# A change to a kernel

A Trainium2 kernel in raw Bass. Each change is traced through the code before it is run; then its result is given, and at the end why.

## The inputs

From the reference program:

~~~python
kernel_name = 'mk_gnn_preln_d1_gnn_r8_5a9f36'
_drawn_inputs = setup_inputs
def setup_inputs(seed: int=0):
    np.random.seed(seed)
    _w = jnp.asarray
    def _rec_inputs():
        import jax
        import jax.numpy as jnp
        _gk = jax.random.key(seed)
        x = -0.000202 + 1 * jax.random.normal(jax.random.fold_in(_gk, 1), (6250, 64), jnp.float32)
        src = jax.random.randint(jax.random.fold_in(_gk, 2), (200000,), 0, 6250, jnp.int32)
        dst = jax.random.randint(jax.random.fold_in(_gk, 3), (200000,), 0, 6250, jnp.int32)
        _o = jnp.argsort(dst, stable=True)
        src = src[_o]
        dst = dst[_o]
        return (x, src, dst)
    x, src, dst = _rec_inputs()
    def _L0_gnn_setup():
        import jax, jax.numpy as jnp
        import numpy as np
        N_NODES = 12500
        N_EDGES = 200000
        D = 64
        def _ngcf_conv(x, W1, W2, src, dst, n_nodes):
            ones = jnp.ones(src.shape[0], dtype=x.dtype)
            deg_out = jnp.clip(jax.ops.segment_sum(ones, src, num_segments=n_nodes), 1.0)
            deg_in = jnp.clip(jax.ops.segment_sum(ones, dst, num_segments=n_nodes), 1.0)
            norm = jax.lax.rsqrt(deg_out[src] * deg_in[dst])
            h_src = x[src]
            h_dst = x[dst]
            msg = (h_src @ W1 + h_src * h_dst @ W2) * norm[:, None]
            agg = jax.ops.segment_sum(msg, dst, num_segments=n_nodes)
            return x @ W1 + agg
        key = jax.random.key(seed)
        ks = jax.random.split(key, 8)
        s = 1.0 / np.sqrt(D)
        return {'x': jax.random.normal(ks[0], (N_NODES, D), dtype=jnp.float32), 'edge_src': jax.random.randint(ks[1], (N_EDGES,), 0, N_NODES, dtype=jnp.int32), 'edge_dst': jax.random.randint(ks[2], (N_EDGES,), 0, N_NODES, dtype=jnp.int32), 'W1_1': jax.random.normal(ks[3], (D, D), dtype=jnp.float32) * s, 'W2_1': jax.random.normal(ks[4], (D, D), dtype=jnp.float32) * s, 'W1_2': jax.random.normal(ks[5], (D, D), dtype=jnp.float32) * s, 'W2_2': jax.random.normal(ks[6], (D, D), dtype=jnp.float32) * s}
    _L0_gnn_all = _L0_gnn_setup()
    _L0_gnn_in = {k: v for k, v in _L0_gnn_all.items() if k in ('W1_1', 'W2_1', 'W1_2', 'W2_2')}
    del _L0_gnn_all
    return {'x': x, 'src': src, 'dst': dst, 'L0_gnn_W1_1': _L0_gnn_in['W1_1'], 'L0_gnn_W2_1': _L0_gnn_in['W2_1'], 'L0_gnn_W1_2': _L0_gnn_in['W1_2'], 'L0_gnn_W2_2': _L0_gnn_in['W2_2']}
def setup_inputs(seed=0):
    import zlib
    import numpy as np
    out = dict(_drawn_inputs(seed))
    spreads = {}
    factors = {}
    for name, (base, spread) in spreads.items():
        noise = np.random.default_rng([zlib.crc32(name.encode()), seed]).standard_normal(out[name].shape)
        drawn = base * np.exp(spread * noise) if base else spread * noise
        out[name] = jnp.asarray(drawn.astype(out[name].dtype))
    for name, factor in factors.items():
        out[name] = (out[name] * factor).astype(out[name].dtype)
    return out
~~~

## The kernel

This version passes the check below. Parts that the changes do not touch are left out, as marked.

~~~python
from contextlib import ExitStack
import concourse.bass as bass
from concourse import mybir
from concourse.alu_op_type import AluOpType as ALU
ACT = mybir.ActivationFunctionType
DT = mybir.dt
F32, I32, U32, I16, U16, U8 = DT.float32, DT.int32, DT.uint32, DT.int16, DT.uint16, DT.uint8
BF16, E4, E5, F32R = DT.bfloat16, DT.float8e4, DT.float8e5, DT.float32r
X_AXIS = mybir.AxisListType.X
N = 6250
E = 200000
D = 64
P = 128
NT = 49
NPAD = NT * P
EPS = 1e-5
HEAD = 522
NHEAD = 3 * P
EROWS = HEAD * (NHEAD + 2)
EPAIRS = HEAD * NHEAD + 2 * P
FAR = 8191
TILES = 25
WIN = P + 1
EC = 1566
EDGE_CUTS = (0, 254, 582, 910, 1238, 1566)
NB = 13
BLOCK_TILES = [[0]] + [[2 * n - 1, 2 * n] for n in range(1, NB)]
BLOCK_NODES = [[NT - 1]] + [list(range(4 * (n - 1), 4 * n)) for n in range(1, NB)]
TILE_ID = [TILES - 1] + list(range(TILES - 1))
GROUPS = [P // 2] + [P] * (TILES - 1)
NARROW = [*range(24), NT - 1]
WIDE = range(24, 48)
PAIRS = [*range(18, 32, 4), *range(32, 48, 2)]
CHUNK = 7
PLAN = "MBMMBMBL" "MPBMPBPPBMPBMPBL" "MPBPPBMPBMPBMPBE"
FIRST_PLAN = "MBMBMBML" "MBMBMBML" "MBMMML" + "P" * 12 + "E"
WIDE_BY_DVE = (1, 2, 4, 5, 7, 8, 10)
WIDEN_AT = ((6, 3), (8, 4), (9, 5), (10, 6), (12, 7), (14, 8), (17, 9), (18, 10), (19, 11))
L1_ORDER = list(range(NB))
L2_ORDER = [11, 12] + list(range(1, 11)) + [0]
PER_BANK = 10
LAG = 10
CHECK = 1563
def slot(t):
    return t if t == NT - 1 else (t & ~3) + 2 * (t & 1) + ((t >> 1) & 1)
def x2_slot(t):
    return 0 if t == NT - 1 else t + 1
def column(hi):
    if hi == NT - 1:
        return hi
    return (hi & ~15) + 4 * (hi & 3) + ((hi >> 2) & 3)
class Line:
    def __init__(self, sem):
        self.sem, self.count, self.steps, self.seen = sem, 0, [], {}
        self.fast = None
    def after(self, *marks):
        for sem, value in marks:
            if self.seen.get(sem.name, 0) < value:
                self.seen[sem.name] = value
                self.steps.append(lambda e, s=sem, v=value: e.wait_ge(s, v))
    def do(self, fn):
        self.count += 1
        self.steps.append(lambda e: fn(e).then_inc(self.sem, 1))
        return (self.sem, self.count)
    def plain(self, fn):
        self.steps.append(fn)
    def dma(self, chan, fn):
        chan.count += 16
        self.steps.append(lambda e: fn(e).then_inc(chan.sem, 16))
        return (chan.sem, chan.count)
    def begin_general(self):
        self.fast, self.steps = self.steps, []
    def run(self, e, flag, flag_mark):
        for step in self.fast:
            step(e)
        e.wait_ge(*flag_mark)
        general = e.value_load(flag, min_val=0, max_val=1)
        with e.If(general):
            for step in self.steps:
                step(e)
def alternate(*parts):
    parts = list(parts)
    while parts:
        parts = [p for p in parts if next(p, parts) is not parts]
class Chan:
    def __init__(self, sem):
        self.sem, self.count = sem, 0
def ngcf_program(nc, x, srcp, headp, dstp, pairs, w11, w21, w12, w22, out):
    ctx = ExitStack()
    sb = lambda name, shape, dt: ctx.enter_context(nc.sbuf_tensor(name, shape, dt))
    sem = lambda name: ctx.enter_context(nc.semaphore(name))
    chan = lambda name: Chan(sem(name))
    spill = nc.dram_tensor("spill", [NB - 3, P, NT * 512], U8).ap()
    keep = nc.dram_tensor("keep", [P, TILES * WIN], I16).ap()
    spill0 = nc.dram_tensor("spill0", [P, NT * P], U8).ap()
    table = [nc.dram_tensor(f"table{i}", [NPAD, D], F32).ap() for i in range(2)]
    PE, DVE, AC, PO, SP = (Line(sem("s_" + n)) for n in ("pe", "dve", "act", "pool", "sp"))
# ... lines 98 to 120 left out
    WA = [sb(f"WA_{i}", [P, D], F32) for i in range(2)]
    WB = [sb(f"WB_{i}", [P, D], F32) for i in range(2)]
    WQ = [sb(f"WQ_{i}", [P, 2 * D], F32) for i in range(2)]
# ... lines 124 to 134 left out
    small = sb("small", [P, 11, NT], F32)
    chk = sb("chk", [P, 32], F32)
    onef = sb("onef", [P, 1], F32)
    flag = sb("flag", [1, 1], I32)
    def cut(t, start, nbytes, dt, p=P):
        return t[0:p, start:start + nbytes].bitcast(dt)
    def over(name, at, n):
        return nc.alloc_sbuf_tensor_at(name, [P, n], F32R, offset=at)[:, :]
    ABYTES = NT * 512
# ... lines 144 to 154 left out
    CODE_AT = {0: (code, 0), 2: (zone, 0)}
    def code_buffer(s):
        t, o = CODE_AT.get(s, (code, 23040 * ((s - 1) % 2)))
        return (cut(t, o, 16384 if s else 8192, U32).rearrange("p (g j) -> p g j", j=32),
                cut(t, o + (16384 if s else 8192), 6656 if s else 3328, U32).rearrange("p (g j) -> p g j", j=13))
    hv = hh.rearrange("p (t d) -> p t d", d=D)
    x1bytes = X1[:, :]
    S = x1bytes[:, 0:4 * EC].bitcast(I32)
    EDGE_MAX = max(b - a for a, b in zip(EDGE_CUTS, EDGE_CUTS[1:]))
# ... lines 164 to 168 left out
    UV = [xrb[:, 2048 * i:2048 * (i + 1)].bitcast(F32) for i in range(2)]
    T = xrb[:, 4096:6144].bitcast(F32)
# ... lines 171 to 183 left out
    pbb = [ctx.enter_context(nc.psum_tensor(f"pbb{i}", [P, 2, 512], F32)) for i in range(2)]
    pb = [pbb[i // 2][:, i % 2, :] for i in range(4)]
    acc = [ctx.enter_context(nc.psum_tensor(f"acc{i}", [P, 512], F32)) for i in range(2)]
    pq = ctx.enter_context(nc.psum_tensor("pq", [P, 512], F32))
    pk = ctx.enter_context(nc.psum_tensor("pk", [P, 512], F32))
# ... lines 189 to 214 left out
        DVE.do(lambda e, t=t: e.memset(t[0:64, 64:128], 0.0))
# ... lines 216 to 220 left out
    for i in range(3):
        w = EDGE_CUTS[i + 1] - EDGE_CUTS[i]
        v_tail = DVE.do(lambda e, i=i, w=w: e.memset(ecode[i % 2][:, 25 * w:25 * w + 8], 0))
    v_chk = DVE.do(lambda e: e.memset(chk[:, :], 0.0))
    DVE.after(p_g2)
    DVE.do(lambda e: e.tensor_scalar(nb1[:, :], g2[:, :], -1.0, 0.5, op0=ALU.mult, op1=ALU.add))
    DVE.after(m_h)
    v_head = DVE.do(lambda e: e.tensor_scalar(headf[:, :], headi[:, :], -1.0, -0.5, op0=ALU.mult, op1=ALU.add))
    v_bias = DVE.do(lambda e: e.tensor_scalar(rb[:, :], g2[:, :], 2.0, None, op0=ALU.add))
    a_beyond, t_found, a_blk, v_base = {}, [], [], []
    def compare_heads(c):
        AC.after(v_head, p_first)
        a_beyond[c] = AC.do(lambda e: e.activation(beyond[:, c, :], first_node, ACT.Sign, bias=headf[:, c:c + 1]))
    def find_blocks():
        PE.after(*a_beyond.values(), v_ones)
        for s in range(TILES):
            t = TILE_ID[s]
            for c in range(3):
                m = PE.do(lambda e, s=s, t=t, c=c: e.matmul(pk[:, 448 + s:449 + s], beyond[:, c, P * t:P * t + P], ones[:, :],
                                                            start=(c == 0), stop=(c == 2)))
        t_found.append(m)
        AC.after(m, v_hb)
        a_blk.append(AC.do(lambda e: e.activation(blk[:, :], pk[:, 448:448 + TILES], ACT.Relu, bias=hbias[:, 0:1], scale=0.5)))
    def block_bases():
        DVE.after(a_blk[0])
        v_base.append(DVE.do(lambda e: e.tensor_scalar(base[:, :], blk[:, :], float(HEAD), HEAD / 2.0, op0=ALU.mult, op1=ALU.add)))
    ch_l2 = [chan(f"d_l2_{i}") for i in range(2)]
    ch_el = [chan(f"d_el_{i}") for i in range(4)]
    dst_rows = dstp.rearrange("(r q) -> r q", q=HEAD)
    a_sign, a_off, a_rr, v_krow, t_tr = {}, {}, {}, {}, {}
    m_l2, m_el = {}, {}
    def gather_block(s):
        PO.after(a_blk[0])
        if s >= 2:
            PO.after(a_sign[s - 2])
        m_l2[s] = PO.dma(ch_l2[s % 2], lambda e: e.indirect_dma_start(
            l2ring[:, s % 2, :], None, dst_rows, bass.IndirectOffsetOnAxis(ap=blk[:, s:s + 1], axis=0)))
    def count_block(s):
        AC.after(m_l2[s], v_bias)
        a_sign[s] = AC.do(lambda e: e.activation(l2ring[:, s % 2, :], l2ring[:, s % 2, :], ACT.Sign, bias=nb1[:, s:s + 1],
                                                 accum_out=acc2[:, s:s + 1]))
        AC.after(a_sign[s], v_base[0])
        a_off[s] = AC.do(lambda e: e.activation(off[:, s:s + 1], acc2[:, s:s + 1], ACT.Identity,
                                                bias=base[:, s:s + 1], scale=-0.5))
    def gather_edges(s):
        PO.after(a_off[s])
        if s >= 4:
            PO.after(v_krow[s - 4])
        m_el[s] = PO.dma(ch_el[s % 4], lambda e: e.indirect_dma_start(
            elring[:, s % 4, :, :].rearrange("p w c -> p (w c)"), None, pairs,
            bass.IndirectOffsetOnAxis(ap=off[:, s:s + 1], axis=0)))
    def rel(s):
        AC.after(m_el[s])
        if s >= 2:
            AC.after(v_krow[s - 2])
        a_rr[s] = AC.do(lambda e: e.activation(rring[:, s % 2, :], elring[:, s % 4, :, 1], ACT.Relu,
                                               bias=rb[:, s:s + 1], scale=-1.0))
    def key_rows(s):
        DVE.after(a_rr[s])
        if s >= 4:
            DVE.after(t_tr[s - 4], m_keep[s - 4])
        v_krow[s] = DVE.do(lambda e: e.scalar_tensor_tensor(krow[:, s % 4, :], rring[:, s % 2, :], -8192.0,
                                                            elring[:, s % 4, :, 0], op0=ALU.mult, op1=ALU.add))
        SP.after(v_krow[s])
        m_keep[s] = SP.dma(ch_keep[s % 4], lambda e: e.dma_start(keep[:, WIN * s:WIN * (s + 1)], krow[:, s % 4, :]))
    ch_keep = [chan(f"d_keep{i}") for i in range(4)]
    m_keep = {}
    v_key, v_mask, t_din, v_din, v_rin = {}, {}, {}, {}, {}
    def key_bank(n):
        return pq if n == 1 else pk
    def key_transpose(n):
        PE.after(p_ident)
        if n >= 2:
            PE.after(v_din[0 if n == 2 else n - 1])
        for i, s in enumerate(BLOCK_TILES[n]):
            PE.after(v_krow[s])
            t_tr[s] = PE.do(lambda e, i=i, s=s: e.transpose(
                key_bank(n)[:, 64 * i:64 * i + 64].bitcast(BF16), krow[:, s % 4, 0:P].bitcast(BF16), identb[:, :]))
    def block_keys(n):
        return K16[:, n % 4, 0:sum(GROUPS[s] for s in BLOCK_TILES[n])]
    def key_store(n):
        keys = block_keys(n)
        w = keys.shape[-1]
        DVE.after(t_tr[BLOCK_TILES[n][-1]])
        if n >= 4:
            DVE.after(v_prep[n - 4])
        if n >= 1:
            DVE.after(v_mask[n - 1])
        v_key[n] = DVE.do(lambda e: e.tensor_scalar(keys, key_bank(n)[:, 0:w // 2].bitcast(I16), 16384.0, None, op0=ALU.add))
        DVE.after(v_key[n])
        if n >= 2:
            DVE.after(t_din[n - 2])
        m = mask[:, n % 2, 0:2 * w].rearrange("p (g r) -> p g r", r=2)
        bit = m[:, :, 1].bitcast(I16)
        v_bit = DVE.do(lambda e: e.tensor_single_scalar(bit, keys, 0x2000, op=ALU.bitwise_and))
        DVE.do(lambda e: e.tensor_single_scalar(m[:, :, 0], keys, 8192.0, op=ALU.is_lt))
        DVE.after(v_bit)
        v_mask[n] = DVE.do(lambda e: e.tensor_single_scalar(m[:, :, 1], bit, 8192.0, op=ALU.is_equal))
    def in_degrees(n):
        PE.after(v_mask[n])
        for i, t in enumerate(BLOCK_NODES[n]):
            t_din[n] = PE.do(lambda e, i=i, t=t: e.matmul(
                key_bank(n)[:, 256 + t:257 + t], mask[:, n % 2, P * i:P * i + P], ones[:, :], start=True, stop=True))
    def in_clip(n):
        t0, t1 = BLOCK_NODES[n][0], BLOCK_NODES[n][-1] + 1
        DVE.after(t_din[n])
        v_din[n] = DVE.do(lambda e: e.tensor_single_scalar(din[:, t0:t1], key_bank(n)[:, 256 + t0:256 + t1], 1.0, op=ALU.max))
    def in_scale_a(n):
        if n not in v_din:
            in_clip(n)
        in_root(n)
    def in_root(n):
        root(din, v_din[n], BLOCK_NODES[n][0], BLOCK_NODES[n][-1] + 1)
    def in_scale_steps(n):
        t0, t1 = BLOCK_NODES[n][0], BLOCK_NODES[n][-1] + 1
        yield from inverse_steps(din, rin, t0, t1)
        v_rin[n] = v_inv[0]
    def in_scale_b(n):
        alternate(in_scale_steps(n))
    v_ecode, t_hist = {}, {}
    v_field, v_scale, v_value, v_elow, a_last, a_value = {}, {}, {}, {}, {}, {}
    AND, SHL, SHR = ALU.bitwise_and, ALU.logical_shift_left, ALU.logical_shift_right
    def edge_temp(i):
        w = EDGE_CUTS[i + 1] - EDGE_CUTS[i]
        m, mh, h, sg, dg, r, value = (t[:, 0:w] for t in edge_temps[:7])
        pair = lambda k: cut(code, 4 * EDGE_MAX * k, 8 * w, U32).rearrange("p (h c) -> p h c", h=2)
        return m, mh, h, sg, dg, r, value, pair(7 + 2 * (i % 2)), pair(11)
    def edge_fields(i):
# ... lines 349 to 359 left out
        DVE.after(mg)
        v_scale[i] = DVE.do(lambda e: e.scalar_tensor_tensor(mh, mh, 127.0 * 2 ** 23, sg, op0=ALU.add, op1=ALU.add))
    def edge_powers(i):
        m, mh, h, sg, dg, r, value, y, _ = edge_temp(i)
        AC.after(v_field[i], v_hb)
        if i >= 2:
            AC.after(v_elow[i - 2], t_hist[i - 2])
        if i:
            AC.after(a_last[i - 1])
        mr = AC.do(lambda e: e.activation(r, m, ACT.Identity, bias=hbias[:, 2:3], scale=-1.0))
        AC.do(lambda e: e.activation(y[:, 1, :], m.bitcast(F32), ACT.Copy, scale=2.0 ** 95))
        AC.after(mr)
        AC.do(lambda e: e.activation(y[:, 0, :], r.bitcast(F32), ACT.Copy))
        a_last[i] = AC.do(lambda e: e.activation(edge_words(i)[1][:, :, 8], h, ACT.Relu, bias=hbias[:, 3:4], scale=32.0))
    def edge_values(i):
        m, mh, h, sg, dg, r, value, y, yv = edge_temp(i)
        DVE.after(v_scale[i])
        if i:
            DVE.after(a_value[i - 1])
        v_value[i] = DVE.do(lambda e: e.scalar_tensor_tensor(value.bitcast(F32), dg, -3.0, mh.bitcast(F32), op0=ALU.add, op1=ALU.mult))
        AC.after(v_value[i])
        if i:
            AC.after(v_ecode[i - 1])
        for k, sign in enumerate((-1.0, 1.0)):
            a_value[i] = AC.do(lambda e, k=k, sign=sign: e.activation(yv[:, k, :], value.bitcast(F32), ACT.Relu, scale=sign))
    def edge_low(i):
        y = edge_temp(i)[7]
        DVE.after(a_last[i])
        if i >= 2:
            DVE.after(t_hist[i - 2])
        lo = edge_words(i)[0]
        for j in range(8):
            op, k = (SHL, 5 - j) if j <= 5 else (SHR, j - 5)
            v_elow[i] = DVE.do(lambda e, j=j, op=op, k=k: e.tensor_scalar(
                lo[:, :, j:16:8].rearrange("p c h -> p h c"), y, k, 0x20202020, op0=op, op1=AND))
    def edge_high(i):
        yv = edge_temp(i)[8]
        DVE.after(a_value[i])
        hi = edge_words(i)[1]
        for j in range(4):
            op, k = (SHL, 5 - 2 * j) if j <= 2 else (SHR, 1)
            v_ecode[i] = DVE.do(lambda e, j=j, op=op, k=k: e.tensor_scalar(
                hi[:, :, j:8:4].rearrange("p c h -> p h c"), yv, k, 0x60606060, op0=op, op1=AND))
    def edge_words(i):
        w = EDGE_CUTS[i + 1] - EDGE_CUTS[i]
        return (ecode[i % 2][:, 0:16 * w].rearrange("p (c j) -> p c j", j=16),
                ecode[i % 2][:, 16 * w:25 * w].rearrange("p (c j) -> p c j", j=9))
    def edge_matmuls(i):
        w = EDGE_CUTS[i + 1] - EDGE_CUTS[i]
        lo, hi = edge_words(i)[0], ecode[i % 2][:, 16 * w:25 * w + 8]
        PE.after(v_ecode[i], v_tail, a_last[i])
        for c in range(w):
            f = lambda e, c=c: e.matmul(pb[0][0:64, 0:64], lo[:, c, :].bitcast(E5), hi[:, 9 * c:9 * c + 16].bitcast(E5),
                                        start=(i == c == 0), stop=(EDGE_CUTS[i] + c == EC - 1))
            if c == w - 1:
                t_hist[i] = PE.do(f)
            else:
                PE.plain(f)
    dout, din, rout, rin, t_a, t_b, t_c, mean, var, rstd, rslot = (small[:, i, :] for i in range(11))
    a_root = [None]
    def root(src, mark, t0=0, t1=NT):
        AC.after(mark)
        if v_inv[0]:
            AC.after(v_inv[0])
        a_root[0] = AC.do(lambda e: e.activation(t_a[:, t0:t1], src[:, t0:t1], ACT.Sqrt))
    v_inv = [None]
    def inverse_steps(src, dst, t0=0, t1=NT):
        a, b, c, s_, d = (t[:, t0:t1] for t in (t_a, t_b, t_c, src, dst))
        DVE.after(a_root[0])
        if v_inv[0]:
            DVE.after(v_inv[0])
        m = DVE.do(lambda e: e.reciprocal(b, a))
        yield
        DVE.after(m)
        m = DVE.do(lambda e: e.tensor_mul(c, b, b))
        yield
        DVE.after(m)
        m = DVE.do(lambda e: e.scalar_tensor_tensor(c, c, -0.5, s_, op0=ALU.mult, op1=ALU.mult))
        yield
        DVE.after(m)
        v_inv[0] = DVE.do(lambda e: e.scalar_tensor_tensor(d, c, 1.5, b, op0=ALU.add, op1=ALU.mult))
    def inverse(src, dst, t0=0, t1=NT):
        alternate(inverse_steps(src, dst, t0, t1))
        return v_inv[0]
    def rsqrt(src, dst, mark):
        root(src, mark)
        return inverse(src, dst)
    a_hist = []
    v_digits = []
    total = pk[:, 384:384 + NT]
    def out_histogram():
        AC.after(t_hist[len(EDGE_CUTS) - 2])
        a_hist.append(AC.do(lambda e: e.activation(hist, pb[0][0:64, 0:33], ACT.Copy, scale=16384.0)))
    def out_digits():
        DVE.after(*a_hist)
        for u in range(2):
            for t in range(3):
                DVE.do(lambda e, t=t, u=u: e.tensor_scalar(
                    digit[:, u, 16 * t:16 * t + 16].rearrange("p (k b s) -> p k s b", k=2, b=4),
                    hist[:, 0:32].rearrange("p (k s u b) -> p u k s b", k=2, s=2, u=2)[:, u], 16 - 8 * t, 255, op0=SHR, op1=AND))
            m = DVE.do(lambda e, u=u: e.tensor_scalar(digit[:, u, 48:49], hist[:, 32:33], 8 * u, 255, op0=SHR, op1=AND))
        DVE.after(m)
        v_digits.append(DVE.do(lambda e: e.tensor_copy(digits, digit)))
        DVE.do(lambda e: e.tensor_reduce(chk[0:64, 17:18], hist, axis=X_AXIS, op=ALU.max))
    t_total = []
    def out_sums():
        PE.after(*v_digits, p_perm)
        for u in range(2):
            m = PE.do(lambda e, u=u: e.matmul(total, perm[:, 64 - 64 * u:192 - 64 * u], digits[:, u, :], start=(u == 0), stop=(u == 1)))
        t_total.append(m)
    def out_degrees():
        DVE.after(*t_total)
        m = DVE.do(lambda e: e.tensor_single_scalar(dout, total, 1.0, op=ALU.max))
        DVE.do(lambda e: e.tensor_reduce(chk[:, 18:19], total, axis=X_AXIS, op=ALU.add))
        root(dout, m)
    NORM = 24
    a_mean, v_shift, v_h = {}, [], []
    def norm_mean(loaded):
        DVE.after(loaded)
        m = DVE.do(lambda e: e.tensor_reduce(mean, xrv, axis=X_AXIS, op=ALU.add))
        DVE.after(m)
        return DVE.do(lambda e: e.tensor_single_scalar(mean, mean, -1.0 / D, op=ALU.mult))
    def first_means():
        DVE.after(m_x)
        m = DVE.do(lambda e: e.tensor_reduce(mean[:, 0:NORM], xrv[:, 0:NORM, :], axis=X_AXIS, op=ALU.add))
        DVE.after(m)
        DVE.do(lambda e: e.tensor_single_scalar(mean[:, 0:NORM], mean[:, 0:NORM], -1.0 / D, op=ALU.mult))
    def tile_means(tiles):
        AC.after(m_x, p_ident)
        for t in tiles:
            junk = cut(scratch, 3072 + 256 * (t - NORM), 256, F32)
            a_mean[t] = AC.do(lambda e, t=t, junk=junk: e.activation(junk, xrv[:, t, :], ACT.Copy, scale=-1.0 / D,
                                                                     accum_out=mean[:, t:t + 1]))
    a_sq, t_ht = {}, {}
    def norm_square(t, m):
        AC.after(m)
        if t >= 1:
            AC.after(a_sq[t - 1])
        a_sq[t] = AC.do(lambda e: e.activation(sqjunk, xrv[:, t, :], ACT.Square, bias=mean[:, t:t + 1],
                                               accum_out=var[:, t:t + 1]))
    def norm_scale_a():
        DVE.after(*a_sq.values())
        root(var, DVE.do(lambda e: e.tensor_scalar(var, var, 1.0 / D, EPS, op0=ALU.mult, op1=ALU.add)))
    def side_by_side(src):
        swapped = lambda t, o: t[:, 0:48].rearrange(o, a=2, b=2)
        DVE.do(lambda e: e.tensor_copy(rslot[:, 48:49], src[:, 48:49]))
        return DVE.do(lambda e: e.tensor_copy(swapped(rslot, "p (m b a) -> p m a b"), swapped(src, "p (m a b) -> p m a b")))
    def norm_shift():
        split = lambda t, o: t[:, 0:48].rearrange(o, a=2, b=2)
        DVE.after(*a_mean.values(), *t_found)
        for a in range(2):
            DVE.do(lambda e, a=a: e.tensor_add(split(hv, "p (m b a) d -> p a m b d")[:, a], split(xrv, "p (m a b) d -> p a m b d")[:, a],
                                               split(mean, "p (m a b) -> p a m b")[:, a].unsqueeze(3).to_broadcast([P, 12, 2, D])))
        v_shift.append(DVE.do(lambda e: e.tensor_add(hv[:, 48], xrv[:, 48], mean[:, 48:49].to_broadcast([P, D]))))
    def first_squares():
        AC.after(*v_shift)
        a_sq[0] = AC.do(lambda e: e.activation(xrv[:, 0:NORM, :], hv[:, 0:NORM, :], ACT.Square))
    def tile_squares(tiles):
        AC.after(*v_shift)
        for q in tiles:
            a_sq[q] = AC.do(lambda e, q=q: e.activation(xrv[:, q, :], hv[:, q, :], ACT.Square, accum_out=var[:, q:q + 1]))
    def first_variances():
        DVE.after(a_sq[0])
        return DVE.do(lambda e: e.tensor_reduce(var[:, 0:NORM], xrv[:, 0:NORM, :], axis=X_AXIS, op=ALU.add))
    def norm_relu(m):
        DVE.after(m)
        v_h.append(DVE.do(lambda e: e.scalar_tensor_tensor(hv, hv, 0.0, bcast(rstd, range(NT)), op0=ALU.max, op1=ALU.mult)))
    def norm_scale_b():
        DVE.after(inverse(var, rstd))
        return DVE.do(lambda e: e.tensor_mul(mean, mean, rstd))
    def norm_apply(t, m, to):
        AC.after(m)
        AC.do(lambda e: e.activation(to[:, t, :], xrv[:, t, :], ACT.Relu, bias=mean[:, t:t + 1], scale=rstd[:, t:t + 1]))
    tbank = [acc[0], acc[1], pq]
    a_xx0 = {}
    def block_cols(n):
        return slice(256 * (n - 1), 256 * n) if n else slice(24 * P, 25 * P)
    def h_transpose(n):
        tiles = BLOCK_NODES[n]
        firsts = [tiles[0], tiles[2]] if n else [NT - 2]
        q = len(a_xx0)
        bank = tbank[q % 3]
        PE.after(p_ident, *v_h)
        if q == 2:
            PE.after(v_din[1])
        if q >= 3:
            PE.after(a_xx0[list(a_xx0)[q - 3]])
        for i, q in enumerate(firsts):
            t_ht[n] = PE.do(lambda e, i=i, q=q: e.transpose(bank[:, P * i:P * i + P], hh[:, D * q:D * q + P], identf[:, :]))
        w = P * len(firsts)
        AC.after(t_ht[n])
        a_xx0[n] = AC.do(lambda e: e.activation(xx[:, block_cols(n)], bank[:, 0:w], ACT.Copy))
    a_q, q_done = {}, []
    def q_cols(n):
        return slice(64 + 256 * (n - 1), 64 + 256 * n) if n else slice(0, 64)
    def first_products(blocks):
        bank = (pq, acc[1])[len(q_done) % 2]
        PE.after(m_w, v_wq, v_din[1], *[a_xx0[n] for n in blocks])
        if len(q_done) >= 2:
            PE.after(q_done[-2])
        else:
            PE.after(*a_xx0.values())
        o = 0
        for n in blocks:
            x0 = block_cols(n).start
            for i in range(2 if n else 1):
                w = WQ[0][:, :] if n else WQ[0][:, D:2 * D]
                c = w.shape[-1]
                m = PE.do(lambda e, o=o, c=c, x=x0 + P * i, w=w: e.matmul(bank[:, o:o + c], xx[:, x:x + P], w, start=True, stop=True))
                o += c
        AC.after(m, t_built[0])
        to = Q1[:, q_cols(blocks[0]).start:q_cols(blocks[-1]).stop]
        q_done.append(AC.do(lambda e: e.activation(to, bank[:, 0:o], ACT.Copy)))
        for n in blocks:
            a_q[n] = q_done[-1]
    v_x1, v_x2 = {}, {}
    def split_hidden(tiles, f, mark):
        n = len(tiles)
        o = X2[:, x2_slot(tiles[0]):x2_slot(tiles[0]) + n, :]
        DVE.after(mark, m_spill[0])
        m = DVE.do(lambda e: e.tensor_copy(o[:, :, 0:64], f))
        yield
        DVE.after(m)
        prev_split[0] = DVE.do(lambda e: e.tensor_sub(o[:, :, 64:128], f, o[:, :, 0:64].bitcast(F32)))
        for t in tiles:
            v_x2[t] = prev_split[0]
    def bcast(v, tiles):
        return v[:, tiles[0]:tiles[0] + len(tiles)].unsqueeze(2).to_broadcast([P, len(tiles), D])
    prev_split = [None]
    a_hi, a_mid, v_rest, v_f = {}, {}, {}, {}
    def split_input(m_rout):
        chunks = [range(a, a + 8) for a in range(0, 48, 8)] + [range(NT - 1, NT)]
        view = lambda o, n: xrb[:, o:o + 256 * n].bitcast(F32).rearrange("p (t d) -> p t d", d=D)
        F, R = ([lambda n, o=2048 * (2 * b + i): view(o, n) for i in range(2)] for b in range(2))
        is_wide = lambda k: chunks[k][0] in WIDE
        def part(k, i):
            tiles = chunks[k]
            a = WIDE.index(tiles[0]) if is_wide(k) else NARROW.index(tiles[0])
            return (X1f if is_wide(k) else X1v)[:, a:a + len(tiles), 64 * i:64 * i + 64]
# ... lines 599 to 632 left out
    def prepare_steps(n):
# ... lines 634 to 648 left out
        DVE.after(m1)
        m3 = DVE.do(lambda e: e.scalar_tensor_tensor(c(EL), c(P1), 16256.0, c(P2), op0=ALU.add, op1=ALU.add))
        yield
        ts(EH, 0x780, 1, AND, SHL)
# ... lines 653 to 655 left out
        DVE.after(m4)
        v_prep[n] = DVE.do(lambda e: e.scalar_tensor_tensor(c(EH), c(EH), 16256.0, c(P2), op0=ALU.add, op1=ALU.add))
    def prepare(n):
        alternate(prepare_steps(n))
    def pick(n, y, which, e_):
        w = sum(GROUPS[s] for s in BLOCK_TILES[n])
        DVE.after(v_prep[n])
        if n:
            DVE.after(v_code[BLOCK_TILES[n - 1][-1]])
        for k in range(4):
            m = DVE.do(lambda e, k=k: e.scalar_tensor_tensor(y[:, k, 0:w], which[:, 0:w], float(k), e_[:, 0:w].bitcast(BF16),
                                                             op0=ALU.is_equal, op1=ALU.mult))
        return m
    def low_values(n):
        v_low[n] = pick(n, yl, KK, EL)
    def high_values(n):
        v_high[n] = pick(n, yh, QQ, EH)
    def columns(s):
        n = 0 if s == 0 else (s + 1) // 2
        o = P * BLOCK_TILES[n].index(s)
        return n, slice(o, o + GROUPS[s]), GROUPS[s]
# ... lines 677 to 695 left out
    def low_words(s, js=range(8)):
        alternate(low_word_steps(s, js))
    def high_words(s):
        n, c, g = columns(s)
        hi = code_buffer(s)[1]
        DVE.after(v_high[n])
        for j in range(4):
            op, k = (ALU.logical_shift_left, 5 - 2 * j) if j <= 2 else (ALU.logical_shift_right, 1)
            nk = 4 if j == 0 else 3
            v_code[s] = DVE.do(lambda e, j=j, op=op, k=k, nk=nk: e.tensor_scalar(
                hi[:, 0:g, j:j + 4 * nk - 3:4].rearrange("p (h g) k -> p h k g", h=2),
                yh[:, 0:nk, c].rearrange("p k (h g) -> p h k g", h=2), k, 0x60606060, op0=op, op1=ALU.bitwise_and))
    def codes(s):
        low_words(s)
        high_words(s)
# ... lines 711 to 713 left out
    def codes_parts(s):
        steps = low_word_steps(s)
        for _ in steps:
            yield
        high_words(s)
        yield
    def a_block(n):
        return Asm if n == 0 else Abuf[n % 2]
    def build_banks(n):
        total = sum(GROUPS[s] for s in BLOCK_TILES[n])
        return [(g0, min(2 * PER_BANK, total - g0)) for g0 in range(0, total, 2 * PER_BANK)]
    def build(n, item):
        g0, ng = item
        b = bank_use[0] % 2
        bank_use[0] += 1
        if b in bank_free:
            PE.after(bank_free[b])
        else:
            PE.after(*a_hist)
        for i in range(ng):
            s, g = BLOCK_TILES[n][(g0 + i) // P], (g0 + i) % P
            lo, hi = code_buffer(s)
            half, c = i // (ng // 2), NT * (i % (ng // 2))
            PE.after(v_code[s])
            f = lambda e, lo=lo, hi=hi, g=g, half=half, c=c: e.matmul(
                pbb[b][:, half, c:c + NT], lo[:, g, :].bitcast(E5), hi[:, g, :].bitcast(E5)[:, 0:NT], start=True, stop=True)
            if i == ng - 1 or g == GROUPS[s] - 1:
                t_built[s] = PE.do(f)
            else:
                PE.plain(f)
        AC.after(t_built[s])
        if n >= 2:
            AC.after(t_applied[n - 2])
        if n >= 3:
            AC.after(m_spill[n - 2])
        o = a_block(n).bitcast(U16)[:, :, g0:g0 + ng].rearrange("p h (b g) -> p b g h", b=2)
        bank_free[b] = AC.do(lambda e: e.activation(
            o, pbb[b][:, :, 0:NT * (ng // 2)].rearrange("p b (g h) -> p b g h", h=NT), ACT.Copy, scale=16384.0))
        a_built[n] = bank_free[b]
    ch_sp = [chan(f"d_sp{i}") for i in range(2)]
    def spill_block(n):
        SP.after(a_built[n])
        m_spill[n] = SP.dma(ch_sp[n % 2], lambda e: e.dma_start(spill[n - 1] if n else spill0,
                                                                a_block(n).rearrange("p h w -> p (h w)")))
    seq = [0]
    t_pair, v_pair, a_wide0 = {}, {}, []
    HI_AT = {column(hi): hi for hi in range(NT)}
    HI_OF = {slot(hi): hi for hi in range(NT)}
    a_t, v_s = {}, {}
    def widen_pair(n, p):
        g = len(PAIRS) * (n - 1) + p
        o, A = wide1[g % 3], a_block(n)[:, PAIRS[p]:PAIRS[p] + 2, :]
        ready = [a_built[n], *([t_pair[g - 3]] if g >= 3 else [])]
        if p in WIDE_BY_DVE:
            DVE.after(*ready)
            v_pair[g] = DVE.do(lambda e: e.tensor_scalar(o, A, 1.0 / 512, None, op0=ALU.mult))
        else:
            AC.after(*ready)
            v_pair[g] = AC.do(lambda e: e.activation(o, A, ACT.Copy, scale=1.0 / 512))
    def widen_first():
        AC.after(a_built[0], *t_found)
        outside, inside = Asm[:, 16:32, :].rearrange("p (a b) w -> p a b w", b=4)[:, :, 2:4, :], Asm[:, 32:48, :]
        AC.do(lambda e: e.activation(wide0[0][:, 0:8, :].rearrange("p (a b) w -> p a b w", b=2), outside, ACT.Copy, scale=1.0 / 512))
        AC.do(lambda e: e.activation(wide0[0][:, 8:20, :], inside[:, 0:12, :], ACT.Copy, scale=1.0 / 512))
        a_wide0.append(AC.do(lambda e: e.activation(wide0[1], inside[:, 12:16, :], ACT.Copy, scale=1.0 / 512)))
    def apply_steps(n):
        k = seq[0]
        seq[0] += 1
        bank = acc[k % 2]
# ... lines 783 to 799 left out
        def low(i, half, a=0, b=w):
            PE.plain(lambda e: e.matmul(bank[64 * half:64 * half + 64, a:b], X1v[:, i, 128:192], A8[:, column(HI_OF[NARROW[i]]), a:b],
                                        start=False, stop=False, skip_group_check=True))
        def mains(i):
            main(i)
            main(i + 1)
        def lows(a, b):
            for i in range(a, b - 1, 2):
                low(i, 0)
                low(i + 1, 1)
            if (b - a) % 2:
                low(b - 1, 0, 0, w // 2)
                low(b - 1, 1, w // 2, w)
        def pair(p):
            g = len(PAIRS) * (n - 1) + p
            PE.after(v_pair[g] if n else a_wide0[0])
            for i in range(2):
                t = slot(HI_AT[PAIRS[p] + i])
                moving = wide1[g % 3][:, i, :] if n else wide0[p // 10][:, 2 * (p % 10) + i, :]
                PE.after(v_x1[t])
                t_pair[g] = PE.do(lambda e, t=t, moving=moving: e.matmul(bank[:, 0:w], X1f[:, t - WIDE[0], :], moving,
                                                                         start=False, stop=False))
        def end(a):
            PE.after(v_x1[NARROW[last]])
            lows(a, last + 1)
            main(last)
        steps, done, low_done, pairs = [], 0, 0, 0
        for kind in FIRST_PLAN if n == 0 else PLAN:
            if kind == "M":
                steps.append((lambda i=done: mains(i), False))
                done += 2
            elif kind == "L":
                steps.append((lambda a=low_done, b=done: lows(a, b), False))
                low_done = done
            elif kind == "P":
                steps.append((lambda p=pairs: pair(p), False))
                pairs += 1
            elif kind == "E":
                steps.append((lambda a=low_done: end(a), False))
            else:
                steps[-1] = (steps[-1][0], True)
# ... lines 841 to 845 left out
    def lin_copy(k, n, layer):
        bank, w, down = acc[k % 2], P * len(BLOCK_NODES[n]), slice(64, 128)
        AC.after(t_applied[n + 100 * layer])
        if k >= 1:
            AC.after(v_s[k - 1])
        a_t[k] = AC.do(lambda e: e.activation(T[down, 0:w], bank[down, 0:w], ACT.Copy))
    def lin_sum_steps(k, n, layer):
        bank, uv = acc[k % 2], UV[k % 2]
# ... lines 854 to 864 left out
    def lin_a(k, n, layer):
        lin_copy(k, n, layer)
        alternate(lin_sum_steps(k, n, layer))
# ... lines 868 to 925 left out
    def lin_c(k, n, layer):
        alternate(lin_c_steps(k, n, layer))
    def lin_relu(k, n):
        AC.after(v_hp[k])
        if k >= 1:
            AC.after(t_h1t[k - 1])
        if n:
            a_h1[k] = AC.do(lambda e: e.activation(h1p[:, :].rearrange("p (i h d) -> p h i d", h=2, d=D), hp[:, :].rearrange("p (h i d) -> p h i d", h=2, d=D), ACT.Relu))
        else:
            a_h1[k] = AC.do(lambda e: e.activation(h1p[:, 0:P].rearrange("p (b d) -> p b d", b=2),
                                                   hp[:, 0:D].unsqueeze(1).to_broadcast([P, 2, D]), ACT.Relu))
# ... lines 937 to 949 left out
    def load_residual(k, n):
        tiles = BLOCK_NODES[n]
        nt = len(tiles)
        if k == NB:
            SP.after(a_sign[TILES - 1])
        if k - NB >= 2:
            SP.after(v_out[k - 2])
        m_res[k] = SP.dma(ch_r[k % 2], lambda e: e.dma_start(
            xres[:, k % 2, 0:D * nt], x[:, D * tiles[0]:D * (tiles[0] + nt)]))
    RING, CHUNKS, BY_DVE = 4, NT // CHUNK, 4
    wide = [over(f"wide{i}", at, 512 * CHUNK) for i, at in enumerate([code_at + 2048 * CHUNK * i for i in range(3)] + [X1_at])]
    HALVES = ((0, 4), (4, CHUNKS))
    ch_ld = [[chan(f"d_ld{i}{h}") for h in range(2)] for i in range(2)]
    v_wide, a_wide, t_chunk, m_load = {}, {}, {}, {}
    def counts_at(j):
        if L2_ORDER[j]:
            return Abuf[(j + 1) % 2]
        return cut(zone, ABYTES * ((j + 1) % 2), NT * P, U8).rearrange("p (h w) -> p h w", h=NT)
    def load_half(j, h):
        n = L2_ORDER[j]
        w = P * len(BLOCK_NODES[n])
        src = spill[n - 1] if n else spill0
        a, b = (CHUNK * c for c in HALVES[h])
        q = CHUNKS * (j - 2) + HALVES[h][1] - 1
        SP.after(m_spill[n], v_wide[q], a_wide[q])
        m_load[j, h] = SP.dma(ch_ld[j % 2][h], lambda e: e.dma_start(counts_at(j)[:, a:b, :].rearrange("p h w -> p (h w)"),
                                                                    src[:, w * a:w * b]))
    def wide_at(q):
        w = P * len(BLOCK_NODES[L2_ORDER[q // CHUNKS]])
        return wide[q % RING][:, 0:CHUNK * w].rearrange("p (t w) -> p t w", w=w)
    def widen(q):
# ... lines 981 to 984 left out
        A = counts_at(j)[:, CHUNK * c:CHUNK * (c + 1), :]
        h = int(c >= HALVES[0][1])
        ready = [m_load[j, h]] if j >= 2 else [a_built[n]]
        if q >= RING:
            ready.append(t_chunk[q - RING])
        else:
            ready += [t_built[TILES - 1]] + ([t_applied[L1_ORDER[-1]]] if q == 3 else [])
# ... lines 992 to 1015 left out
    def check_graph():
# ... lines 1017 to 1026 left out
        m = DVE.do(lambda e: e.scalar_tensor_tensor(scrap[:, 0:CHECK], dn[:, 0:CHECK], 0.0, dn[:, 1:CHECK + 1],
                                                    op0=ALU.add, op1=ALU.is_gt, accum_out=chk[:, 0:1]))
        yield
        for k in range(1, (P - 1) // LAG + 1):
            w = P - LAG * k
            DVE.after(m)
            m = DVE.do(lambda e, k=k, w=w: e.scalar_tensor_tensor(
                scrap[:, 0:TILES * w].rearrange("p (s w) -> p s w", w=w), kall[:, :, 0:w], -1.0,
                kall[:, :, LAG * k:LAG * k + w], op0=ALU.min, op1=ALU.is_equal, accum_out=chk[:, k:k + 1]))
            yield
        DVE.after(m)
        DVE.do(lambda e: e.tensor_reduce(chk[:, 16:17], kall[:, :, P], axis=X_AXIS, op=ALU.min))
        m = DVE.do(lambda e: e.tensor_reduce(chk[:, 19:20], chk[:, 1:16], axis=X_AXIS, op=ALU.add))
        DVE.after(m)
        for o, i, c, op in ((24, 0, 0.0, ALU.is_gt), (25, 19, 6.5, ALU.is_gt), (26, 16, 0.0, ALU.is_lt),
                            (27, 17, 16777215.5, ALU.is_gt), (28, 18, 0.0, ALU.add)):
            m = DVE.do(lambda e, o=o, i=i, c=c, op=op: e.tensor_single_scalar(chk[:, o:o + 1], chk[:, i:i + 1], c, op=op))
        yield
        PE.after(m)
        m = PE.do(lambda e: e.matmul(pk[0:1, 0:5], onef[:, :], chk[:, 24:29], start=True, stop=True))
        DVE.after(m)
        m = DVE.do(lambda e: e.tensor_copy(chk[0:1, 0:4], pk[0:1, 0:4]))
        m = DVE.do(lambda e: e.tensor_single_scalar(chk[0:1, 4:5], pk[0:1, 4:5], float(P * EC), op=ALU.not_equal))
        DVE.after(m)
        m = DVE.do(lambda e: e.tensor_reduce(chk[0:1, 5:6], chk[0:1, 0:5], axis=X_AXIS, op=ALU.add))
        DVE.after(m)
        flag_mark.append(DVE.do(lambda e: e.tensor_single_scalar(flag[:, :], chk[0:1, 5:6], 0.5, op=ALU.is_gt)))
        yield
    def search(s):
        if s < TILES:
            count_block(s)
            gather_edges(s)
            if s + 2 < TILES:
                gather_block(s + 2)
    def row(s):
        rel(s)
        key_rows(s)
    AC.after(v_onef)
    AC.do(lambda e: e.activation(hbias[:, 1:2], onef[:, :], ACT.Sqrt))
# ... lines 1066 to 1068 left out
    edge_low(0)
    edge_high(0)
    edge_matmuls(0)
    compare_heads(0)
    edge_fields(1)
    edge_powers(1)
    edge_values(1)
    compare_heads(1)
    compare_heads(2)
    tile_means(range(24, 33))
    first_means()
    edge_low(1)
    edge_high(1)
    find_blocks()
    edge_matmuls(1)
    gather_block(0)
    gather_block(1)
    edge_fields(2)
    edge_powers(2)
    edge_values(2)
    block_bases()
    search(0)
    search(1)
    tile_means(range(33, 49))
    edge_low(2)
    edge_high(2)
    edge_matmuls(2)
    edge_fields(3)
    rel(0)
    rel(1)
    edge_powers(3)
    edge_values(3)
    norm_shift()
    search(2)
    search(3)
    key_rows(0)
    key_rows(1)
    first_squares()
    edge_low(3)
    edge_high(3)
    rel(2)
    rel(3)
    key_transpose(0)
    edge_matmuls(3)
    edge_fields(4)
    edge_powers(4)
    edge_values(4)
    key_rows(2)
    key_rows(3)
    search(4)
    tile_squares(range(24, 49))
    edge_low(4)
    edge_high(4)
    m_var = first_variances()
    edge_matmuls(4)
    key_transpose(1)
    key_store(0)
    DVE.after(m_var)
    norm_scale_a()
    key_store(1)
    in_degrees(0)
    in_degrees(1)
    rel(4)
    key_rows(4)
    search(5)
    search(6)
    m_scale = inverse(var, rstd)
    norm_relu(m_scale)
    rel(5)
    rel(6)
    search(7)
    search(8)
    prepare(0)
    low_values(0)
    high_values(0)
    in_clip(0)
    in_clip(1)
    out_histogram()
    in_root(0)
    in_root(1)
    for n in [*range(1, 13), 0]:
        h_transpose(n)
    key_transpose(2)
    out_digits()
    out_sums()
    codes(0)
    start, *rest = build_banks(0)
    build(0, start)
    in_scale_b(0)
    in_scale_b(1)
    out_degrees()
    key_rows(5)
    key_rows(6)
    prepare(1)
    for item in rest:
        build(0, item)
    m_rout = inverse(dout, rout)
    for blocks in ((0, 1), (2, 3), (4, 5), (6, 7), (8, 9), (10, 11), (12,)):
        first_products(blocks)
    low_values(1)
    high_values(1)
    codes(1)
    widen_first()
    splitting = split_input(m_rout)
    next(splitting)
    key_store(2)
    between = [(build, 1, item) for item in build_banks(1)[:6]]
    build(*between.pop(0)[1:])
    woven = codes_parts(2)
    for k, _ in enumerate(splitting):
        if between:
            f, *args = between.pop(0)
            f(*args)
        if k == 2:
            in_degrees(2)
        if k == 5:
            in_clip(2)
        if k == 6:
            in_root(2)
        next(woven, None)
    for _ in woven:
        pass
    for f, *args in between:
        f(*args)
    def run_steps(n, steps, banks, then):
        for j, (step, build_next) in enumerate(steps):
            step()
            if build_next and banks:
                build(n + 1, banks.pop(0))
            for f in then.get(j, ()):
                f()
        assert not banks
    k, steps = apply_steps(0)
    spill_block(0)
    first, second = BLOCK_TILES[2]
    run_steps(0, steps, build_banks(1)[6:], {
        0: [lambda: alternate(prepare_steps(2), in_scale_steps(2)), lambda: low_values(2), lambda: high_values(2), lambda: codes(first)],
        18: [lambda: key_transpose(3), lambda: key_store(3)]})
    prev = (k, 0)
    for n in L1_ORDER[1:]:
        k, steps = apply_steps(n)
        if n <= NB - 3:
            spill_block(n)
        then = {}
        at = lambda j, f, *a: then.setdefault(j, []).append(lambda: f(*a))
        pk_, pn = prev
        widen_pair(n, 0)
        lin_copy(pk_, pn, 0)
        if n == 1:
            widen_pair(n, 1)
        if n < NB - 1:
# ... lines 1220 to 1234 left out
        if n < NB - 3:
            for s in BLOCK_TILES[n + 3]:
                at(4, rel, s)
                at(9, key_rows, s)
        at(9, lin_b, pk_, pn, 0)
        parts = [lin_c_steps(pk_, pn, 0)]
        if n < NB - 2:
            first = BLOCK_TILES[n + 2][0]
            at(11, in_root, n + 2)
            parts.append(prepare_steps(n + 2))
            at(13, low_values, n + 2)
            at(14, high_values, n + 2)
# ... lines 1247 to 1255 left out
        if n + 3 < NB:
            at(20, key_transpose, n + 3)
            at(20, key_store, n + 3)
        if n == NB - 2:
# ... lines 1260 to 1300 left out
    def all_wait():
        marks = [(line.sem, line.count) for line in lines if line.count]
        for line in lines:
            line.after(*marks)
# ... lines 1305 to 1319 left out
    def loaded(dst, src):
        return SP.dma(ch_f, lambda e: e.dma_start(dst, src))
    gx = cut(code, 0, 4 * NPAD, F32)
    hg = cut(zone, 62720, 4 * NT * D, F32).rearrange("p (t d) -> p t d", d=D)
    U, V = UV
    def transposed(b, src, nt):
        dup = T[:, 0:P * nt].rearrange("p (t b d) -> p t b d", b=2, d=D)
        AC.after((AC.sem, AC.count))
        m = AC.do(lambda e: e.activation(dup, src.unsqueeze(2).to_broadcast([P, nt, 2, D]), ACT.Relu))
        PE.after(m)
        for i in range(nt):
            m = PE.do(lambda e, i=i: e.transpose(pq[:, P * i:P * i + P], T[:, P * i:P * i + P], identf[:, :]))
        AC.after(m)
        AC.do(lambda e: e.activation(gx[:, 512 * b:512 * b + P * nt], pq[:, 0:P * nt], ACT.Copy))
    def passed(e, s, value=1):
        e.wait_ge(s, value)
        e.sem_clear(s)
# ... lines 1337 to 1363 left out
    def degree_codes(e):
        with e.Fori(0, EC) as c:
            passed(e, q_pe)
            e.tensor_copy(cur, field[:, bass.ds(c, 1), :].rearrange("p c k -> p (c k)")).then_inc(q_own, 1)
            passed(e, q_own)
            e.tensor_scalar(los, count[:, 0:128], cur[:, 0:1], None, op0=ALU.is_equal)
            e.tensor_scalar(his[:, 0:NT], count[:, 0:NT], cur[:, 1:2], None, op0=ALU.is_equal)
            e.tensor_scalar(lod, count[:, 0:128], cur[:, 2:3], None, op0=ALU.is_equal)
            e.tensor_scalar(hid[:, 0:NT], count[:, 0:NT], cur[:, 3:4], None, op0=ALU.is_equal).then_inc(q_dve, 1)
        passed(e, q_pe)
    def degree_sums(e):
        e.matmul(pb[0][:, 0:NT], zero[:, 0:128], zero[:, 0:NT], start=True, stop=False)
        e.matmul(pb[1][:, 0:NT], zero[:, 0:128], zero[:, 0:NT], start=True, stop=False).then_inc(q_pe, 1)
        with e.Fori(0, EC) as c:
            passed(e, q_dve)
            e.matmul(pb[0][:, 0:NT], los, his[:, 0:NT], start=False, stop=False)
            e.matmul(pb[1][:, 0:NT], lod, hid[:, 0:NT], start=False, stop=False).then_inc(q_pe, 1)
# ... lines 1381 to 1397 left out
    def rows_of(b):
        return slice(64 * (b // 7), 64 * (b // 7) + 64)
# ... lines 1400 to 1415 left out
    def edge_rows(e, src):
        with e.Fori(0, EC) as c:
            passed(e, q_idx)
            e.indirect_dma_start(row, None, src, bass.IndirectOffsetOnAxis(ap=curi, axis=0)).then_inc(q_row, 16)
            e.wait_ge(q_row, 16)
            e.dma_reset(range(q_row.num, q_row.num + 1))
            e.sem_clear(q_row)
            e.sem_inc(q_got)
    def edge_sums(e):
        for b in range(NB):
            m = e.matmul(sums[b % 7][rows_of(b), :], zero[:, 0:64], zero, start=True, stop=False, skip_group_check=True)
        m.then_inc(q_pe, 1)
        with e.Fori(0, EC) as c:
            passed(e, q_dve)
            for part in range(3):
                for b in range(NB):
                    m = e.matmul(sums[b % 7][rows_of(b), :], parts[:, 64 * part:64 * part + 64], hot[:, 512 * b:512 * b + 512],
                                 start=False, stop=False, skip_group_check=True)
            m.then_inc(q_pe, 1)
# ... lines 1435 to 1483 left out
_INS = ["x", "src", "dst", "L0_gnn_W1_1", "L0_gnn_W2_1", "L0_gnn_W1_2", "L0_gnn_W2_2"]
def kernel(**inputs):
# ... lines 1486 to 1504 left out
    args = [nc.dram_tensor(k, v.shape, mybir.dt.from_np(v.dtype), kind="ExternalInput").ap() for k, v in arrays.items()]
    o = nc.dram_tensor("out_0_dram", (P, NT * D), F32, kind="ExternalOutput").ap()
# ... lines 1507 to 1510 left out
~~~

## The check

Each version is built for the chip and then run in the instruction-level simulator with its race detector on. The run must end, and the outputs must be finite and agree with the reference within bounds. A version can fail by a data race, a semaphore race, a deadlock, NaN or inf, wrong values, a read of memory that it has not written, or a refusal by the build. The simulator fills memory that was never written with NaN and refuses most reads of bytes that still belong to an earlier tile. The race detector takes semaphore waits and drains, with what follows from them, as order. Queue order serves between TensorE's matmuls and transposes, except in the row-tile case below; on another engine it does not order a compute instruction's write after an earlier compute instruction's read, whatever the distance. It also counts as data races, when nothing orders them, two engines on one PSUM bank and 32-partition quadrant, reads included; two matmuls from different row tiles of one tiling mode into one bank and quadrant; and two Pool instructions in which different Q7 cores both read or both write the same 16 partitions, the cores being counted from each operand's start partition. A wait on an engine's compute instruction covers its earlier compute instructions. Most reads of SBUF or PSUM bytes last written under another tensor's name are refused, padding included.

## Change 1, to the kernel above

~~~diff
--- before.py
+++ after.py
@@ -291,7 +291,7 @@
     def key_transpose(n):
         PE.after(p_ident)
         if n >= 2:
-            PE.after(v_din[0 if n == 2 else n - 1])
+            PE.after(v_din[0 if n == 2 else n - 1], *v_total)
         for i, s in enumerate(BLOCK_TILES[n]):
             PE.after(v_krow[s])
             t_tr[s] = PE.do(lambda e, i=i, s=s: e.transpose(
@@ -461,7 +461,7 @@
         DVE.after(m)
         v_digits.append(DVE.do(lambda e: e.tensor_copy(digits, digit)))
         DVE.do(lambda e: e.tensor_reduce(chk[0:64, 17:18], hist, axis=X_AXIS, op=ALU.max))
-    t_total = []
+    t_total, v_total = [], []
     def out_sums():
         PE.after(*v_digits, p_perm)
         for u in range(2):
@@ -470,7 +470,7 @@
     def out_degrees():
         DVE.after(*t_total)
         m = DVE.do(lambda e: e.tensor_single_scalar(dout, total, 1.0, op=ALU.max))
-        DVE.do(lambda e: e.tensor_reduce(chk[:, 18:19], total, axis=X_AXIS, op=ALU.add))
+        v_total.append(DVE.do(lambda e: e.tensor_reduce(chk[:, 18:19], total, axis=X_AXIS, op=ALU.add)))
         root(dout, m)
     NORM = 24
     a_mean, v_shift, v_h = {}, [], []
@@ -1120,8 +1120,8 @@
     edge_low(4)
     edge_high(4)
     m_var = first_variances()
+    key_transpose(1)
     edge_matmuls(4)
-    key_transpose(1)
     key_store(0)
     DVE.after(m_var)
     norm_scale_a()
@@ -1129,9 +1129,9 @@
     in_degrees(0)
     in_degrees(1)
     rel(4)
-    key_rows(4)
     search(5)
     search(6)
+    key_rows(4)
     m_scale = inverse(var, rstd)
     norm_relu(m_scale)
     rel(5)
@@ -1141,27 +1141,28 @@
     prepare(0)
     low_values(0)
     high_values(0)
+    codes(0)
+    out_histogram()
     in_clip(0)
     in_clip(1)
-    out_histogram()
     in_root(0)
     in_root(1)
     for n in [*range(1, 13), 0]:
         h_transpose(n)
-    key_transpose(2)
-    out_digits()
-    out_sums()
-    codes(0)
+        if n == 4:
+            out_digits()
+            out_sums()
+    key_rows(5)
     start, *rest = build_banks(0)
     build(0, start)
     in_scale_b(0)
     in_scale_b(1)
     out_degrees()
-    key_rows(5)
     key_rows(6)
     prepare(1)
     for item in rest:
         build(0, item)
+    key_transpose(2)
     m_rout = inverse(dout, rout)
     for blocks in ((0, 1), (2, 3), (4, 5), (6, 7), (8, 9), (10, 11), (12,)):
         first_products(blocks)
~~~

### Trace

1. Hunks in order.
 - `key_transpose`: PE also waits `*v_total` for n >= 2. It writes cols 0:128 of `pk` (n=1: `pq`).
 - New list `v_total`, filled in `out_degrees` with the mark of the DVE reduce that reads `total` = `pk[:, 384:433]`.
 - `key_transpose(1)` goes ahead of `edge_matmuls(4)` on PE (`pq`, `pb[0]`, `ecode[0]`).
 - `key_rows(4)` goes behind `search(5)`, `search(6)` (`krow[0]`, `elring`).
 - `codes(0)` goes ahead of the clips and digits (DVE, bytes 0..11520 of `code`).
 - `out_histogram` precedes `in_clip`.
 - `out_digits`/`out_sums` sit after the fourth `h_transpose`.
 - `key_rows(5)` precedes `build(0, start)`.
 - `key_transpose(2)` follows the rest of block 0's build.

2. Names at emission. `out_degrees()` precedes `key_transpose(2)`, so `v_total` holds one mark. The n=0 and n=1 calls skip the branch. For n=3 the same mark is already in `PE.seen`.

3. Does `key_transpose(2)` collide on `pk`? DVE readers before it are `key_store(0)`, `in_clip(0)` (col 304) and the two `out_degrees` reads. `v_total` is the last of them, and waiting on it covers the earlier ones. The ACT read `a_blk` reaches PE through `v_krow`. The next DVE reader, `key_store(2)`, waits `t_tr[4]`. The bank is clear on both sides.

4. Does `out_sums` collide earlier? It waits `v_digits`. On DVE, `in_clip(0)` precedes `out_digits`, so its `pk` read is covered. After `v_digits`, DVE does the `hist` reduce, `key_rows(5)` and `in_scale_b`, none in `pk`; `out_degrees` waits `t_total`. The u=0 matmul has start=True and u=1 follows on PE with nothing between; `h_transpose` uses `acc[0]`, `acc[1]`, `pq`. By the Trainium skill's PSUM page a start clears bits of its own bank only, so no sum is lost.

5. `krow` ring. `key_rows(4)` writes slot 0 after `t_tr[0]`; `key_rows(5)` slot 1 after `t_tr[1]`; `key_rows(6)` slot 2 after `t_tr[2]`. Tiles 1 and 2 are in `key_transpose(1)`, already emitted. Slots 3 and 0 hold tiles 3 and 4 until `key_transpose(2)`. `key_rows(7)` comes with n=1 of the layer loop and finds `t_tr[3]`. `search(5)` needs `v_krow[1]`, `search(6)` `v_krow[2]`, `search(8)` `v_krow[4]`: all are emitted. `search` uses ACT and Pool only, so moving `key_rows(4)` leaves every queue as it was.

6. Could PE stall for ever? `key_transpose(1)` waits `v_krow[2]`, which needs `a_rr[2]` and lies on DVE before `edge_low(4)`; nothing there needs `edge_matmuls(4)`. `key_transpose(2)` waits `v_total`: DVE reaches it after `codes(0)`, clips, digits, `key_rows(5)` and `in_scale_b`. Those need `t_din[1]`, `a_hist`, `a_root` and `t_total`, all earlier on their queues. `build(0, start)` needs `v_code[0]`, now earlier still. No cycle among printed waits.

7. `codes(0)` now runs before DVE waits `a_hist`. Are the bytes of `code` free? `edge_temp` pairs lie there from k=7. ACT's last uses are covered by `edge_low(4)` (`a_last[4]`) and `edge_high(4)` (`a_value[4]`). DVE's own reads are covered by later self waits, such as `DVE.after(v_high[n])`. Could `hist` share these bytes? Formerly its final DVE read preceded `codes(0)` with no printed self wait between, which would have been a race; sharing is unlikely. `low_word_steps` is left out. `low_values(1)` still waits `v_code[0]`.

8. `t_tr[2]` formerly implied `t_hist[4]`; now it does not. DVE writes in `key_store(1)`, `norm_relu`, `prepare(0)`, the picks and `codes(0)` may overlap PE's reads of `ecode[0]`; the wait on `t_din[1]` comes later, in `in_clip(1)`. Does one of those targets share bytes with `ecode[0]`? `K16` and `mask` were already written by `key_store(0)` under `t_tr[0]`, which never covered `edge_matmuls(4)`. `hv` was written by `norm_shift` earlier. `code` carries the edge temporaries while `ecode` is live. For `yl`, `yh`, `KK`, `EL` the allocations are left out, so this stays open without a printed fault.

9. `key_transpose(1)` on `pq` between chunks of the edge histogram: the sum is in `pb[0]`, another bank, so its bits survive. `key_store(1)` waits `t_tr[2]`, and `h_transpose` at q=2 waits `v_din[1]` before reusing `pq`.

10. Weighing. The riskiest printed access is the late write of `pk` by `key_transpose(2)`, closed by `PE.after(v_din[0 if n == 2 else n - 1], *v_total)`. The residual doubt is step 8's lost cover of `ecode[0]`, which would show as a data race. The forecast is a pass.

Verdict before the run: it passes the check (chance of passing: 77 in 100).

### Result

The version passed the check.

## Why change 1 passed

A near version failed with a data race:

~~~text
PsumBankConflict: PSUM bank conflict (core 0): PE WRITE(pk) and the earlier DVE READ(pk) both use PSUM bank 7, partitions 0-31, and nothing orders them: the earlier instruction is DVE instruction #188 and engine PE is only synchronized with DVE instructions through #176.
Prior Instruction I-2610 : DVE TensorReduce out=[dt.float32@chk_set+18:[[32, 128], [1, 1]]] in=[dt.float32@pk_set+384:[[512, 128], [1, 49]]] op=AluOpType.add axis=AxisListType.X  update:S[s_dve]++1
[cut]
~~~

From that version to this one:

~~~diff
--- before.py
+++ after.py
@@ -292,5 +292,5 @@
         PE.after(p_ident)
         if n >= 2:
-            PE.after(v_din[0 if n == 2 else n - 1])
+            PE.after(v_din[0 if n == 2 else n - 1], *v_total)
         for i, s in enumerate(BLOCK_TILES[n]):
             PE.after(v_krow[s])
@@ -462,5 +462,5 @@
         v_digits.append(DVE.do(lambda e: e.tensor_copy(digits, digit)))
         DVE.do(lambda e: e.tensor_reduce(chk[0:64, 17:18], hist, axis=X_AXIS, op=ALU.max))
-    t_total = []
+    t_total, v_total = [], []
     def out_sums():
         PE.after(*v_digits, p_perm)
@@ -471,5 +471,5 @@
         DVE.after(*t_total)
         m = DVE.do(lambda e: e.tensor_single_scalar(dout, total, 1.0, op=ALU.max))
-        DVE.do(lambda e: e.tensor_reduce(chk[:, 18:19], total, axis=X_AXIS, op=ALU.add))
+        v_total.append(DVE.do(lambda e: e.tensor_reduce(chk[:, 18:19], total, axis=X_AXIS, op=ALU.add)))
         root(dout, m)
     NORM = 24
@@ -1153,5 +1153,4 @@
             out_digits()
             out_sums()
-    key_transpose(2)
     key_rows(5)
     start, *rest = build_banks(0)
@@ -1164,4 +1163,5 @@
     for item in rest:
         build(0, item)
+    key_transpose(2)
     m_rout = inverse(dout, rout)
     for blocks in ((0, 1), (2, 3), (4, 5), (6, 7), (8, 9), (10, 11), (12,)):
~~~

The rule, given by the Trainium skill's PSUM page and by the message, is that two engines may not use one PSUM bank and 32-partition quadrant unordered, even at different columns. `key_transpose(2)` writes columns 0 to 127 of `pk`; the DVE reduce in `out_degrees` reads `total`, `pk[:, 384:433]`. Same bank.

The near version called `key_transpose(2)` right after the `h_transpose` loop, before `out_degrees()` was emitted, waiting only for `p_ident`, `v_din[0]` and key rows. The message names the reduce as DVE #188 and says PE had synchronized through #176. The printed order fits: if `v_digits` is #176, then the `hist` reduce is 177, `key_rows(5)` 178, the two `in_scale_b` chains 179 to 186, the max 187 and the `total` reduce 188. The PE write is likely a `key_transpose(2)` transpose; the shown text gives no PE instruction.

Here `v_total.append(...)` records the reduce and `PE.after(v_din[0 if n == 2 else n - 1], *v_total)` waits for it. The call must come after `out_degrees()`, or the list is empty and the line adds nothing; that is why the move belongs to it.

In the starting kernel `key_transpose(2)` preceded `out_sums` on PE, so `DVE.after(*t_total)` ordered the reads after the transposes, and `key_transpose(3)` waits for `v_din[2]`, later on DVE.

On a chip. No chip run of this version is shown, and a pass in the simulator leaves that open.

The trace in hindsight. The forecast was right. Steps 2 and 3 decided it: the list holds one mark when `key_transpose(2)` is emitted, and waiting on that mark covers every earlier DVE read of `pk`. The near message concerns exactly that pair. Step 7 left `low_word_steps` unseen and called the sharing of `hist` and `code` "unlikely", a guess. Step 8 rested on left-out allocations; its doubt about `ecode[0]` is settled for the simulator by the pass. Its argument for `K16` and `mask` was also incomplete: `key_store(0)` writes slot 0 of each, while `key_store(1)` writes slot 1. Step 8 named the wait in `in_clip(1)`, but `in_clip(0)` already waits for `t_din[0]`, which also follows `edge_matmuls(4)` on PE.

To carry over. To check when a PE write is moved past another engine's read of the same PSUM bank: that its waits cover the last such read, by naming it or a later compute instruction of that engine or through a chain of waits, even at other columns; when marks are collected in a Python list, check that the list is filled before the line that unpacks it runs.
